# A change to a kernel

A Trainium2 kernel in Tile for eight cores. Each change is traced through the code before it is run; then its result is given, and at the end why.

## The inputs

From the reference program:

~~~python
kernel_name = 'mk_prb_d1_jaxref_r4_f24f47'
~~~

The reference program's inputs, by name, type and shape, before any split over the cores:

~~~text
L0_attn_x: bfloat16 [16, 1024, 256]
L0_attn_w_qkv: bfloat16 [768, 256]
L0_attn_b_qkv: bfloat16 [768]
L0_attn_w_out: bfloat16 [256, 256]
L0_attn_b_out: bfloat16 [256]
L0_ffn_base_w: bfloat16 [256, 256]
L0_ffn_base_b: bfloat16 [256]
L0_ffn_lora_A: bfloat16 [256, 8]
L0_ffn_lora_B: bfloat16 [8, 8, 256]
L0_ffn_router_w: bfloat16 [8, 256]
L0_ffn_router_b: bfloat16 [8]
~~~

## The kernel

This version passes the check below.

~~~python
from collections import deque
import ml_dtypes
import numpy as np
import concourse.bass as bass
from concourse import mybir
F32 = mybir.dt.float32
BF = mybir.dt.bfloat16
AF = mybir.ActivationFunctionType
ALU = mybir.AluOpType
AX = mybir.AxisListType
PSUM = bass.MemoryType.PSUM
T, D, H, DH = 1024, 256, 16, 16
NBLK = T // 128
SWAP32 = [i ^ 1 for i in range(32)]
def input_shard_spec():
    return {"L0_attn_x": (("core_a", "core_b", "hbm"), None, None)}
def _rope_tables():
    inv = (1.0 / 10000.0 ** (np.arange(0, DH, 2, dtype=np.float32) / np.float32(DH))).astype(np.float32)
    ang = np.arange(T, dtype=np.float32)[None, :] * inv[:, None]
    cos, sin = np.cos(ang), np.sin(ang)
    ct = np.zeros((128, T), np.float32)
    st = np.zeros((128, T), np.float32)
    for p in range(128):
        i = (p % DH) // 2
        ct[p] = cos[i]
        st[p] = -sin[i] if p % 2 == 0 else sin[i]
    return ct.astype(ml_dtypes.bfloat16), st.astype(ml_dtypes.bfloat16)
def head_of(g, i):
    t, v = g // 2, g % 2
    return 8 * t + 2 * i + v
class K:
    pass
def kernel(tc, ins, outs):
    nc = tc.nc
    out = outs[0]
    x = ins["L0_attn_x"]
    ct_np, st_np = _rope_tables()
    ct_d = nc.inline_tensor(ct_np, name="rope_cos")
    st_d = nc.inline_tensor(st_np, name="rope_sin")
    id_d = nc.inline_tensor(np.eye(128, dtype=np.float32).astype(ml_dtypes.bfloat16), name="ident")
    msk = np.zeros((128, 2), np.float32)
    for p in range(128):
        msk[p, (p // DH) % 2] = 1.0
    mk_d = nc.inline_tensor(msk, name="headmask")
    ET = mybir.EngineType
    with (
        tc.tile_pool(name="const", bufs=1) as cp,
        tc.tile_pool(name="work", bufs=2) as wp,
        tc.tile_pool(name="prp", bufs=3) as prp,
        tc.tile_pool(name="pp", bufs=7) as ppool,
        tc.tile_pool(name="psS", bufs=3, space=PSUM) as psS,
        tc.tile_pool(name="psA", bufs=1, space=PSUM) as psA,
        tc.tile_pool(name="psM", bufs=1, space=PSUM) as psM,
        nc.allow_low_precision(reason="bf16 activations"),
        tc.manual_schedule(engines={ET.PE, ET.Activation, ET.DVE, ET.Pool, ET.SP}),
    ):
        xs = cp.tile([128, 16, D], BF, name="xs")
        xv = x.rearrange("b (k p) f -> p (b k) f", p=128)
        wq_raw = cp.tile([128, 6, D], BF, name="wq_raw")
        wqv = ins["L0_attn_w_qkv"].rearrange("(t p) d -> p t d", p=128)
        ident = cp.tile([128, 128], BF, name="ident")
        ct = cp.tile([128, T], BF, name="ct")
        st = cp.tile([128, T], BF, name="st")
        hm = cp.tile([128, 2], F32, name="hm")
        bqk_b = cp.tile([128, 4], BF, name="bqk_b")
        bv = cp.tile([128, D], BF, name="bv")
        br = cp.tile([128, 8], BF, name="br")
        wo_raw = cp.tile([128, 2, D], BF, name="wo_raw")
        bw_raw = cp.tile([128, 2, D], BF, name="bw_raw")
        AR = cp.tile([128, 2, 16], BF, name="AR")
        rw_raw = cp.tile([8, D], BF, name="rw_raw")
        Bm_raw = cp.tile([64, D], BF, name="Bm_raw")
        bo2 = cp.tile([1, 2, D], BF, name="bo2")
        nc.gpsimd.memset(ident[:], 1.0)
        nc.gpsimd.affine_select(
            ident[:], ident[:], pattern=[[1, 128]], compare_op=ALU.is_equal, fill=0.0, base=0, channel_multiplier=-1
        )
        nc.sync.dma_start(out=xs[:, 0:2, :], in_=xv[:, 0:2, :])
        nc.scalar.dma_start(out=wq_raw[:, 0:4, :], in_=wqv[:, 0:4, :])
        nc.sync.dma_start(out=ct[:], in_=ct_d[:, :])
        with nc.allow_non_contiguous_dma(reason="tiny bias"):
            nc.scalar.dma_start(
                out=bqk_b[:], in_=ins["L0_attn_b_qkv"][0:512].rearrange("(t p) -> p t", p=128)
            )
        nc.sync.dma_start(out=st[:], in_=st_d[:, :])
        nc.scalar.dma_start(out=hm[:], in_=mk_d[:, :])
        nc.sync.dma_start(out=xs[:, 2:4, :], in_=xv[:, 2:4, :])
        nc.sync.dma_start(out=wq_raw[:, 4:6, :], in_=wqv[:, 4:6, :])
        nc.sync.dma_start(out=bv[:], in_=ins["L0_attn_b_qkv"][512:768].partition_broadcast(128))
        for c in range(1, 4):
            nc.sync.dma_start(out=xs[:, 4 * c : 4 * c + 4, :], in_=xv[:, 4 * c : 4 * c + 4, :])
        nc.sync.dma_start(out=wo_raw[:], in_=ins["L0_attn_w_out"].rearrange("(t p) d -> p t d", p=128))
        nc.sync.dma_start(out=bw_raw[:], in_=ins["L0_ffn_base_w"].rearrange("(t p) d -> p t d", p=128))
        nc.sync.dma_start(out=rw_raw[:], in_=ins["L0_ffn_router_w"][:, :])
        nc.sync.dma_start(out=AR[:, :, 0:8], in_=ins["L0_ffn_lora_A"].rearrange("(k p) r -> p k r", p=128))
        nc.sync.dma_start(out=Bm_raw[:], in_=ins["L0_ffn_lora_B"].rearrange("e r d -> (e r) d"))
        nc.sync.dma_start(out=br[:], in_=ins["L0_ffn_router_b"][:].partition_broadcast(128))
        nc.sync.dma_start(out=bo2[:, 0, :], in_=ins["L0_attn_b_out"][:].unsqueeze(0))
        nc.sync.dma_start(out=bo2[:, 1, :], in_=ins["L0_ffn_base_b"][:].unsqueeze(0))
        eps = 1e-5
        half = cp.tile([128, 4], F32, name="half")
        nc.gpsimd.memset(half[:], -0.5)
        B = []
        for b in range(2):
            k = K()
            k.xnT = cp.tile([128, 2, T], BF, name=f"xnT{b}")
            k.mv = cp.tile([128, 8, 2], F32, name=f"mv{b}")
            k.rstd = cp.tile([128, 8], F32, name=f"rstd{b}")
            k.KT = [cp.tile([128, T], BF, name=f"KT{b}{t}") for t in range(2)]
            k.Q = [[cp.tile([128, T], BF, name=f"Q{b}{t}{v}") for v in range(2)] for t in range(2)]
            k.V = cp.tile([128, 8, H, 32], BF, name=f"V{b}")
            k.zT = cp.tile([65, T], BF, name=f"zT{b}")
            k.pre = [None] * 2
            B.append(k)
        On = [cp.tile([128, 16, 32], BF, name=f"On{i}") for i in range(2)]
        mine = cp.tile([128, 16, D], BF, name="mine")
        every = cp.tile([128, 8, 16, D], BF, name="every")
        WT = cp.tile([128, 2, 768], BF, name="WT")
        WTs = cp.tile([128, 2, 512], BF, name="WTs")
        bqk = cp.tile([128, 4], F32, name="bqk")
        bqks = cp.tile([128, 4], F32, name="bqks")
        baseT = cp.tile([128, 2, D], BF, name="baseT")
        Wo = cp.tile([128, 4, D], BF, name="Wo")
        Bm = cp.tile([65, D], BF, name="Bm")
        wpad = cp.tile([128, 2, 4, 4, 32], BF, name="wpad")
        def ln_stats(b, js):
            k = B[b]
            for j in js:
                stt = wp.tile([128, 6], F32, name="bn")
                nc.vector.bn_stats(stt[:], xs[:, 8 * b + j, :])
                nc.vector.bn_aggr(k.mv[:, j, :], stt[:])
        def ln_rstd(b, j0, n):
            k = B[b]
            vs = wp.tile([128, 4], F32, name="vs")
            nc.gpsimd.tensor_scalar(vs[:, 0:n], k.mv[:, j0 : j0 + n, 1], eps, None, ALU.add)
            nc.gpsimd.tensor_tensor(k.rstd[:, j0 : j0 + n], vs[:, 0:n], half[:, 0:n], ALU.pow)
        def ln_apply(b, j, o):
            k = B[b]
            nc.vector.tensor_scalar(
                o, xs[:, 8 * b + j, :], k.mv[:, j, 0:1], k.rstd[:, j : j + 1], ALU.subtract, ALU.mult
            )
        def ln_seg(b, j0, n):
            k = B[b]
            xn = wp.tile([128, 4, D], BF, name="xn")
            ln_stats(b, range(j0, j0 + n // 2))
            yield 200 * n
            ln_stats(b, range(j0 + n // 2, j0 + n))
            ln_rstd(b, j0, n)
            yield 200 * n
            for j in range(n):
                ln_apply(b, j0 + j, xn[:, j, :])
            yield 260 * n
            for j1 in range(0, n, 2):
                ps = psM.tile([128, 2, 512], BF, name="M")
                for j in range(2):
                    for kt in range(2):
                        nc.tensor.transpose(
                            ps[:, kt, 128 * j : 128 * j + 128],
                            xn[:, j1 + j, 128 * kt : 128 * kt + 128],
                            ident[:],
                        )
                a = 128 * (j0 + j1)
                nc.vector.tensor_copy(k.xnT[:, :, a : a + 256], ps[:, :, 0:256])
                yield 600
        def qk_mm(b, j0, n, t, isk, swapped, p):
            k = B[b]
            col = 128 * t + (256 if isk else 0)
            w = WTs if swapped else WT
            for kt in range(2):
                nc.tensor.matmul(
                    p,
                    lhsT=w[:, kt, col : col + 128],
                    rhs=k.xnT[:, kt, 128 * j0 : 128 * (j0 + n)],
                    start=kt == 0,
                    stop=kt == 1,
                )
        def qk_seg(b, j0, n, t, isk):
            k = B[b]
            bi = (2 if isk else 0) + t
            sl = slice(128 * j0, 128 * (j0 + n))
            w = 128 * n
            p1 = psM.tile([128, 512], F32, name="M")
            qk_mm(b, j0, n, t, isk, False, p1[:, 0:w])
            t1 = wp.tile([128, 512], BF, name="t1")
            nc.vector.scalar_tensor_tensor(
                t1[:, 0:w], p1[:, 0:w], bqk[:, bi : bi + 1], ct[:, sl], ALU.add, ALU.mult
            )
            yield 200 * n
            p2 = psM.tile([128, 512], F32, name="M")
            qk_mm(b, j0, n, t, isk, True, p2[:, 0:w])
            t2 = wp.tile([128, 512], BF, name="t2")
            nc.vector.scalar_tensor_tensor(
                t2[:, 0:w], p2[:, 0:w], bqks[:, bi : bi + 1], st[:, sl], ALU.add, ALU.mult
            )
            if isk:
                nc.vector.tensor_tensor(k.KT[t][:, sl], t1[:, 0:w], t2[:, 0:w], ALU.add)
            else:
                nc.vector.tensor_tensor(t1[:, 0:w], t1[:, 0:w], t2[:, 0:w], ALU.add)
                for v in range(2):
                    nc.gpsimd.tensor_scalar(k.Q[t][v][:, sl], t1[:, 0:w], hm[:, v : v + 1], None, ALU.mult)
            yield 260 * n
        def v_pair(b, j0):
            k = B[b]
            ps = psM.tile([128, 2, D], F32, name="M")
            for jj in range(2):
                j = j0 + jj
                for kt in range(2):
                    nc.tensor.matmul(
                        ps[:, jj, :],
                        lhsT=k.xnT[:, kt, 128 * j : 128 * j + 128],
                        rhs=WT[:, kt, 512:768],
                        start=kt == 0,
                        stop=kt == 1,
                    )
            nc.vector.tensor_tensor(
                k.V[:, j0 : j0 + 2, :, 0:16],
                ps[:].rearrange("p j (h d) -> p j h d", h=H),
                bv[:].rearrange("p (h d) -> p h d", h=H).unsqueeze(1).broadcast_to([128, 2, H, DH]),
                ALU.add,
            )
            yield 750
        def prep_rest():
            nc.gpsimd.memset(wpad[:], 0.0)
            for g in range(4):
                t, v = g // 2, g % 2
                src = wo_raw[:].rearrange("p n (t i v d) -> p n t i v d", t=2, i=4, v=2)[:, :, t, :, v, :]
                nc.gpsimd.tensor_copy(wpad[:, :, g, :, 0:16], src)
            bps = psM.tile([128, 2, 512], BF, name="M")
            for kt in range(2):
                for n in range(2):
                    nc.tensor.transpose(
                        bps[:, kt, 128 * n : 128 * n + 128], bw_raw[:, n, 128 * kt : 128 * kt + 128], ident[:]
                    )
                nc.tensor.transpose(
                    bps[:, kt, 256:264], rw_raw[:, 128 * kt : 128 * kt + 128], ident[0:8, 0:8]
                )
            nc.vector.tensor_copy(baseT[:], bps[:, :, 0:256])
            nc.vector.tensor_copy(AR[:, :, 8:16], bps[:, :, 256:264])
            yield 800
            ops = psM.tile([128, 4, D], BF, name="M")
            for g in range(4):
                for n in range(2):
                    nc.tensor.transpose(
                        ops[:, g, 128 * n : 128 * n + 128],
                        wpad[:, n, g, :, :].rearrange("p i d -> p (i d)"),
                        ident[:],
                    )
            nc.vector.tensor_copy(Wo[:], ops[:])
            yield 1100
            nc.vector.tensor_scalar(Bm[0:64, :], Bm_raw[:], 2.0, None, ALU.mult)
            nc.vector.tensor_tensor(Bm[64:65, :], bo2[:, 0, :], bo2[:, 1, :], ALU.add)
            yield 400
        def ffn(b):
            k = B[b]
            ps = psM.tile([128, 8, 16], F32, name="M")
            for j in range(8):
                for kt in range(2):
                    nc.tensor.matmul(
                        ps[:, j, :],
                        lhsT=k.xnT[:, kt, 128 * j : 128 * j + 128],
                        rhs=AR[:, kt, :],
                        start=kt == 0,
                        stop=kt == 1,
                    )
            lg = wp.tile([128, 8, 8], F32, name="lg")
            mid = wp.tile([128, 8, 8], F32, name="mid")
            nc.vector.tensor_tensor(
                lg[:], ps[:, :, 8:16], br[:].unsqueeze(1).broadcast_to([128, 8, 8]), ALU.add
            )
            nc.vector.tensor_copy(mid[:], ps[:, :, 0:8])
            mx = wp.tile([128, 8], F32, name="mx")
            nc.vector.tensor_reduce(mx[:], lg[:], AX.X, ALU.max)
            nc.vector.tensor_tensor(lg[:], lg[:], mx[:].unsqueeze(2).broadcast_to([128, 8, 8]), ALU.subtract)
            yield 800
            ge = wp.tile([128, 8, 8], F32, name="ge")
            nc.scalar.activation(ge[:], lg[:], AF.Exp)
            yield 0
            yield 1700
            sm = wp.tile([128, 8], F32, name="sm")
            nc.vector.tensor_reduce(sm[:], ge[:], AX.X, ALU.add)
            nc.vector.reciprocal(sm[:], sm[:])
            gb = wp.tile([128, 8, 8], BF, name="gb")
            nc.vector.tensor_tensor(gb[:], ge[:], sm[:].unsqueeze(2).broadcast_to([128, 8, 8]), ALU.mult)
            z = wp.tile([128, 8, 64], BF, name="z")
            nc.vector.tensor_tensor(
                z[:].rearrange("p j (e r) -> p j e r", e=8),
                gb[:].unsqueeze(3).broadcast_to([128, 8, 8, 8]),
                mid[:].unsqueeze(2).broadcast_to([128, 8, 8, 8]),
                ALU.mult,
            )
            yield 1200
            zp = psM.tile([64, 1024], BF, name="M")
            for j in range(8):
                nc.tensor.transpose(zp[:, 128 * j : 128 * j + 128], z[:, j, :], ident[:])
            nc.vector.tensor_copy(k.zT[0:64, :], zp[:])
            yield 1100
            for j in range(8):
                ps = psM.tile([128, D], F32, name="M")
                tk = slice(128 * j, 128 * j + 128)
                for kt in range(2):
                    nc.tensor.matmul(
                        ps[:], lhsT=k.xnT[:, kt, tk], rhs=baseT[:, kt, :], start=kt == 0, stop=False
                    )
                nc.tensor.matmul(ps[:], lhsT=k.zT[:, tk], rhs=Bm[:], start=False, stop=True)
                if j % 4 == 0:
                    k.pre[j // 4] = prp.tile([128, 4, D], F32, name="pre")
                nc.vector.tensor_tensor(k.pre[j // 4][:, j % 4, :], ps[:], xs[:, 8 * b + j, :], ALU.add)
                yield 600
        def oproj(b, OT, j):
            k = B[b]
            ps = psM.tile([128, D], F32, name="M")
            off = 128 * (j % 4)
            for g in range(4):
                nc.tensor.matmul(
                    ps[:],
                    lhsT=OT[g][:, off : off + 128],
                    rhs=Wo[:, g, :],
                    start=g == 0,
                    stop=g == 3,
                )
            nc.vector.tensor_tensor(mine[:, 8 * b + j, :], ps[:], k.pre[j // 4][:, j % 4, :], ALU.add)
            yield 700
        ov = out.rearrange("(r b) (k p) f -> p r (b k) f", b=2, p=128)
        def send(cc, si, lo, n):
            inc = cc.remote_dma_broadcast_einops(
                every[:, :, lo : lo + n, :],
                mine[:, lo : lo + n, :],
                remote_sem=cc.sems[si],
                repeat="R p b f -> S p R b f",
            )
            cc.wait_inc(cc.sems[si], inc, acquire=[every[:, :, lo : lo + n, :]])
        def store(lo, n, engs):
            for r in range(8):
                engs[r % len(engs)].dma_start(out=ov[:, r, lo : lo + n, :], in_=every[:, r, lo : lo + n, :])
        misc = deque()
        done = set()
        budget = [0.0]
        def add(key, cost, gen):
            misc.append([key, cost, gen])
        def step():
            try:
                return next(misc[0][2])
            except StopIteration:
                done.add(misc.popleft()[0])
                return 0
        def pump(amount):
            budget[0] = min(budget[0] + amount, 1500.0)
            while misc and budget[0] > 0:
                budget[0] -= step()
        def need(keys):
            while misc and any(m[0] in keys for m in misc):
                step()
        def drain(gen):
            for _ in gen:
                pass
        def load():
            return sum(m[1] for m in misc)
        SEGS = [[(0, 2), (2, 2), (4, 4)], [(0, 4), (4, 4)]]
        def add_seg(b, j0, n, what):
            for it in what:
                if it == "ln":
                    add(("ln", b, j0), 660 * n + 300 * n, ln_seg(b, j0, n))
                elif it[0] == "v":
                    for jj in range(0, n, 2):
                        add(("v", b, j0), 750, v_pair(b, j0 + jj))
                else:
                    t = int(it[1])
                    add((it[0], b, j0, t), 460 * n, qk_seg(b, j0, n, t, it[0] == "k"))
        def keys_s(b, q0, w, t):
            r = []
            for j0, n in SEGS[b]:
                if 128 * j0 < q0 + w:
                    r.append(("k", b, j0, t))
                    if 128 * (j0 + n) > q0:
                        r.append(("q", b, j0, t))
            return r
        def keys_v(b, jmax):
            return [("v", b, j0) for j0, n in SEGS[b] if j0 <= jmax]
        def units(q0, w):
            pcs = []
            for j in range((q0 + w) // 128):
                qs = max(q0, 128 * j)
                pcs.append((j, qs - q0, q0 + w - qs))
            res = []
            rest = pcs[:]
            while rest:
                first = rest.pop(0)
                cur, tot = [first], first[2]
                for p in rest[:]:
                    if tot + p[2] <= 512:
                        cur.append(p)
                        tot += p[2]
                        rest.remove(p)
                co, lst = 0, []
                for (j, qo, ww) in cur:
                    lst.append((j, qo, co, ww))
                    co += ww
                res.append(lst)
            return res
        pend = deque()
        def flush_pv(n):
            while len(pend) > n:
                pend.popleft()()
        def normalize(acc, q0, w, OT, g):
            nb = w // 32
            t1 = wp.tile([128, 16, 32], F32, name="nt")
            nc.vector.transpose(t1[:, 0:nb, :].rearrange("p a b -> p (a b)"), acc[:, 0:w])
            rc = wp.tile([128, 16], F32, name="rc")
            nc.vector.reciprocal(rc[:, 0:nb], t1[:, 0:nb, 16])
            o = On[g % 2]
            nc.vector.tensor_tensor(
                o[:, 0:nb, 0:16],
                t1[:, 0:nb, 0:16],
                rc[:, 0:nb].unsqueeze(2).broadcast_to([128, nb, 16]),
                ALU.mult,
            )
            if g not in OT:
                OT[g] = wp.tile([128, 512], BF, name=f"OT{g}")
            lo = q0 % 512
            nc.vector.transpose(OT[g][:, lo : lo + w], o[:, 0:nb, :].rearrange("p a b -> p (a b)"))
        def group(b, q0, w, g, rate, OT):
            k = B[b]
            t, v = g // 2, g % 2
            need(keys_s(b, q0, w, t))
            spec = units(q0, w)
            accbox = []
            nun = len(spec)
            for ui, pieces in enumerate(spec):
                W = sum(p[3] for p in pieces)
                Ps = []
                for pr in range(2):
                    heads = (2 * pr, 2 * pr + 1)
                    s = psS.tile([128, 2, 512], F32, name="S")
                    for (j, qo, co, ww) in pieces:
                        for hi, i in enumerate(heads):
                            nc.tensor.matmul(
                                s[:, hi, co : co + ww],
                                lhsT=k.KT[t][32 * i : 32 * i + 32, 128 * j : 128 * j + 128],
                                rhs=k.Q[t][v][32 * i : 32 * i + 32, q0 + qo : q0 + qo + ww],
                                start=True,
                                stop=True,
                                tile_position=(32 * i, 0),
                            )
                    P = ppool.tile([128, 2, 512], BF, name="P")
                    nc.scalar.activation(P[:, :, 0:W], s[:, :, 0:W], AF.Exp, scale=0.25)
                    for (j, qo, co, ww) in pieces:
                        if 128 * j >= q0:
                            nc.gpsimd.affine_select(
                                P[:, :, co : co + 128],
                                P[:, :, co : co + 128],
                                pattern=[[0, 2], [1, 128]],
                                compare_op=ALU.is_ge,
                                fill=0.0,
                                base=0,
                                channel_multiplier=-1,
                            )
                    Ps.append(P)
                def pv(ui=ui, pieces=pieces, Ps=Ps):
                    if ui == 0:
                        accbox.append(psA.tile([128, 512], F32, name="A"))
                    acc = accbox[0]
                    for pi, (j, qo, co, ww) in enumerate(pieces):
                        for i in range(4):
                            h = head_of(g, i)
                            nc.tensor.matmul(
                                acc[32 * i : 32 * i + 32, qo : qo + ww],
                                lhsT=k.V[:, j, h, :],
                                rhs=Ps[i // 2][:, i % 2, co : co + ww],
                                start=ui == 0 and pi == 0,
                                stop=ui == nun - 1 and pi == len(pieces) - 1,
                                tile_position=(0, 32 * i),
                                skip_group_check=True,
                            )
                    if ui == nun - 1:
                        normalize(acc, q0, w, OT, g)
                pv.norm = ui == nun - 1
                pv.v = keys_v(b, max(p[0] for p in pieces))
                pend.append(pv)
                r = rate * W / 512.0
                if len(pend) > 2:
                    need(pend[0].v)
                    if not pend[0].norm:
                        pump(r / 2)
                        r = r / 2
                flush_pv(2)
                pump(r)
        k0 = B[0]
        ln_stats(0, range(2))
        ln_rstd(0, 0, 2)
        xn = wp.tile([128, 4, D], BF, name="xn")
        for j in range(2):
            ln_apply(0, j, xn[:, j, :])
        wps = psS.tile([128, 2, 1024], BF, name="S")
        def wt_transpose(ts):
            for t in ts:
                for kt in range(2):
                    nc.tensor.transpose(
                        wps[:, kt, 128 * t : 128 * t + 128], wq_raw[:, t, 128 * kt : 128 * kt + 128], ident[:]
                    )
        def wt_evac(t):
            def two(ap):
                return ap[:, :, 0:512].rearrange("p k (s c) -> p k s c", s=2)[:, :, :, 128 * t : 128 * t + 128]
            nc.scalar.copy(two(WT), two(wps))
            sv = two(wps).rearrange("p k s (a two) -> p k s a two", two=2)
            dv = two(WTs).rearrange("p k s (a two) -> p k s a two", two=2)
            for kt in range(2):
                nc.scalar.copy(dv[:, kt, :, :, 0], sv[:, kt, :, :, 1])
                nc.scalar.copy(dv[:, kt, :, :, 1], sv[:, kt, :, :, 0])
        wt_transpose((0, 2, 1, 3))
        wt_evac(0)
        nc.gpsimd.tensor_copy(bqk[:], bqk_b[:])
        nc.vector.stream_shuffle(bqks[:], bqk[:], SWAP32)
        nc.gpsimd.memset(k0.V[:, 0:2, :, 16:32], 1.0)
        xp = [psM.tile([128, 512], BF, name="M"), psA.tile([128, 512], BF, name="A")]
        for j in range(2):
            for kt in range(2):
                nc.tensor.transpose(
                    xp[kt][:, 128 * j : 128 * j + 128], xn[:, j, 128 * kt : 128 * kt + 128], ident[:]
                )
        nc.vector.tensor_copy(k0.xnT[:, 0, 0:256], xp[0][:, 0:256])
        nc.scalar.copy(k0.xnT[:, 1, 0:256], xp[1][:, 0:256])
        s1 = psS.tile([128, 2, 512], F32, name="S")
        s2 = psS.tile([128, 2, 512], F32, name="S")
        a1 = psA.tile([128, 512], F32, name="A")
        a2 = psM.tile([128, 512], F32, name="M")
        pq = (s1[:, 0, 0:256], s2[:, 0, 0:256])
        pk = (a1[:, 0:256], a2[:, 0:256])
        for isk, (p1, p2) in ((False, pq), (True, pk)):
            qk_mm(0, 0, 2, 0, isk, False, p1)
            qk_mm(0, 0, 2, 0, isk, True, p2)
        for isk, (p1, p2) in ((False, pq), (True, pk)):
            bi = 2 if isk else 0
            t1 = wp.tile([128, 512], BF, name="t1")
            t2 = wp.tile([128, 512], BF, name="t2")
            nc.vector.scalar_tensor_tensor(
                t1[:, 0:256], p1, bqk[:, bi : bi + 1], ct[:, 0:256], ALU.add, ALU.mult
            )
            nc.scalar.activation(t2[:, 0:256], p2, AF.Identity, bias=bqks[:, bi : bi + 1])
            nc.vector.tensor_tensor(t2[:, 0:256], t2[:, 0:256], st[:, 0:256], ALU.mult)
            if isk:
                nc.vector.tensor_tensor(k0.KT[0][:, 0:256], t1[:, 0:256], t2[:, 0:256], ALU.add)
            else:
                nc.vector.tensor_tensor(t1[:, 0:256], t1[:, 0:256], t2[:, 0:256], ALU.add)
                for v in range(2):
                    nc.gpsimd.tensor_scalar(
                        k0.Q[0][v][:, 0:256], t1[:, 0:256], hm[:, v : v + 1], None, ALU.mult
                    )
        wt_evac(1)
        wt_transpose((4, 5))
        nc.scalar.copy(WT[:, :, 512:768], wps[:, :, 512:768])
        for o in On:
            nc.gpsimd.memset(o[:], 0.0)
        nc.gpsimd.memset(k0.V[:, 2:8, :, 16:32], 1.0)
        with tc.collective(replica_groups=[list(range(8))], shared_outs=[every[:]], sems=5) as cc:
            def ndu(q0, w):
                return sum(sum(p[3] for p in u) for u in units(q0, w)) / 512.0 * 4
            def run_chunk(b, q0, w, OT, extra=0, hook=None):
                rate = (load() + extra) / ndu(q0, w)
                for g in range(4):
                    group(b, q0, w, g, rate, OT)
                    if hook is not None:
                        hook(g)
            def send_item(key, si, lo, n):
                def gen():
                    yield 2500
                    send(cc, si, lo, n)
                    store(lo, n, [nc.sync])
                    yield 0
                add(key, 2500, gen())
            OTs = [{} for _ in range(6)]
            add_seg(0, 0, 2, ["v", "k1", "q1"])
            add_seg(0, 2, 2, ["ln", "k0", "q0", "v"])
            run_chunk(0, 0, 256, OTs[0])
            add_seg(0, 2, 2, ["k1", "q1"])
            add_seg(0, 4, 4, ["ln", "k0", "q0"])
            run_chunk(0, 256, 256, OTs[0])
            for b in range(2):
                nc.gpsimd.memset(B[b].zT[64:65, :], 1.0)
            nc.gpsimd.memset(B[1].V[:, :, :, 16:32], 1.0)
            add_seg(0, 4, 4, ["v", "k1", "q1"])
            add_seg(1, 0, 4, ["ln"])
            add_seg(1, 4, 4, ["ln", "k0", "q0", "v"])
            add_seg(1, 0, 4, ["k0", "v"])
            add("prep", 2300, prep_rest())
            add(("ffn", 0), 11000, ffn(0))
            run_chunk(0, 512, 512, OTs[1], extra=-5000)
            add_seg(1, 0, 4, ["k1"])
            add_seg(1, 4, 4, ["k1", "q1"])
            for j in range(2):
                add(("o", 0, j), 700, oproj(0, OTs[0], j))
            for j in range(2, 4):
                add(("o", 0, j), 700, oproj(0, OTs[0], j))
            send_item(("s", 0), 0, 0, 4)
            def hook1(g):
                if g == 0:
                    for j in range(4, 8):
                        add(("o", 0, j), 700, oproj(0, OTs[1], j))
                    send_item(("s", 1), 1, 4, 4)
                    add(("ffn", 1), 11000, ffn(1))
                    add_seg(1, 0, 4, ["q0", "q1"])
            run_chunk(1, 512, 512, OTs[2], extra=19000, hook=hook1)
            def hook2(g):
                if g == 0:
                    for j in range(4, 8):
                        add(("o", 1, j), 700, oproj(1, OTs[2], j))
                    send_item(("s", 2), 2, 12, 4)
            run_chunk(1, 0, 384, OTs[3], extra=5300, hook=hook2)
            def hook3(g):
                if g == 0:
                    need([m[0] for m in misc])
                if g == 2:
                    for j in range(3):
                        drain(oproj(1, OTs[3], j))
                if g == 3:
                    send(cc, 3, 8, 3)
                    store(8, 3, [nc.sync])
            run_chunk(1, 384, 128, OTs[3], hook=hook3)
            flush_pv(0)
            drain(oproj(1, OTs[3], 3))
            send(cc, 4, 11, 1)
            store(11, 1, [nc.sync, nc.scalar])
~~~

## The check

Each version is built for the chip and then run in the instruction-level simulator with its race detector on. The run must end, and the outputs must be finite and agree with the reference within bounds. A version can fail by a data race, a semaphore race, a deadlock, NaN or inf, wrong values, a read of memory that it has not written, or a refusal by the build. The simulator fills memory that was never written with NaN and refuses most reads of bytes that still belong to an earlier tile. Tile gives a tile its slot at its first write; tiles of one tag take their slots in the order in which the code first writes them, while other ready work may be reordered; a deadlock over slots is found when the kernel is built.

## Change 1, to the kernel above

~~~diff
--- before.py
+++ after.py
@@ -1,4 +1,5 @@
 from collections import deque
+from contextlib import ExitStack
 import ml_dtypes
 import numpy as np
 import concourse.bass as bass
@@ -48,12 +49,19 @@
         tc.tile_pool(name="work", bufs=2) as wp,
         tc.tile_pool(name="prp", bufs=3) as prp,
         tc.tile_pool(name="pp", bufs=7) as ppool,
-        tc.tile_pool(name="psS", bufs=3, space=PSUM) as psS,
         tc.tile_pool(name="psA", bufs=1, space=PSUM) as psA,
-        tc.tile_pool(name="psM", bufs=1, space=PSUM) as psM,
+        ExitStack() as pstack,
         nc.allow_low_precision(reason="bf16 activations"),
         tc.manual_schedule(engines={ET.PE, ET.Activation, ET.DVE, ET.Pool, ET.SP}),
     ):
+        ps = K()
+        def open_psum(ns, nm):
+            pstack.close()
+            ps.S = pstack.enter_context(tc.tile_pool(name=f"psS{ns}", bufs=ns, space=PSUM))
+            ps.M = pstack.enter_context(tc.tile_pool(name=f"psM{nm}", bufs=nm, space=PSUM))
+        def mtile(shape, dt):
+            return ps.M.tile(shape, dt, name="M")
+        open_psum(2, 3)
         xs = cp.tile([128, 16, D], BF, name="xs")
         xv = x.rearrange("b (k p) f -> p (b k) f", p=128)
         wq_raw = cp.tile([128, 6, D], BF, name="wq_raw")
@@ -139,29 +147,32 @@
             nc.vector.tensor_scalar(
                 o, xs[:, 8 * b + j, :], k.mv[:, j, 0:1], k.rstd[:, j : j + 1], ALU.subtract, ALU.mult
             )
-        def ln_seg(b, j0, n):
+        def ln_seg(b, j0, n, early=False):
             k = B[b]
             xn = wp.tile([128, 4, D], BF, name="xn")
             ln_stats(b, range(j0, j0 + n // 2))
-            yield 200 * n
+            yield "d", 200 * n
             ln_stats(b, range(j0 + n // 2, j0 + n))
             ln_rstd(b, j0, n)
-            yield 200 * n
+            yield "d", 200 * n
+            for j in range(n // 2):
+                ln_apply(b, j0 + j, xn[:, j, :])
+            yield "d", 130 * n
+            for j in range(n // 2, n):
+                ln_apply(b, j0 + j, xn[:, j, :])
+            yield "d", 130 * n
+            pt = mtile([128, 2, 512], BF)
             for j in range(n):
-                ln_apply(b, j0 + j, xn[:, j, :])
-            yield 260 * n
-            for j1 in range(0, n, 2):
-                ps = psM.tile([128, 2, 512], BF, name="M")
-                for j in range(2):
-                    for kt in range(2):
-                        nc.tensor.transpose(
-                            ps[:, kt, 128 * j : 128 * j + 128],
-                            xn[:, j1 + j, 128 * kt : 128 * kt + 128],
-                            ident[:],
-                        )
-                a = 128 * (j0 + j1)
-                nc.vector.tensor_copy(k.xnT[:, :, a : a + 256], ps[:, :, 0:256])
-                yield 600
+                for kt in range(2):
+                    nc.tensor.transpose(
+                        pt[:, kt, 128 * j : 128 * j + 128], xn[:, j, 128 * kt : 128 * kt + 128], ident[:]
+                    )
+            dst = k.xnT[:, :, 128 * j0 : 128 * (j0 + n)]
+            if early:
+                nc.scalar.copy(dst, pt[:, :, 0 : 128 * n])
+            else:
+                nc.vector.tensor_copy(dst, pt[:, :, 0 : 128 * n])
+            yield "p", 0 if early else 280 * n
         def qk_mm(b, j0, n, t, isk, swapped, p):
             k = B[b]
             col = 128 * t + (256 if isk else 0)
@@ -174,19 +185,19 @@
                     start=kt == 0,
                     stop=kt == 1,
                 )
-        def qk_seg(b, j0, n, t, isk):
+        def qk_seg(b, j0, n, t, isk, early=False):
             k = B[b]
             bi = (2 if isk else 0) + t
             sl = slice(128 * j0, 128 * (j0 + n))
             w = 128 * n
-            p1 = psM.tile([128, 512], F32, name="M")
+            p1 = mtile([128, 512], F32)
             qk_mm(b, j0, n, t, isk, False, p1[:, 0:w])
             t1 = wp.tile([128, 512], BF, name="t1")
             nc.vector.scalar_tensor_tensor(
                 t1[:, 0:w], p1[:, 0:w], bqk[:, bi : bi + 1], ct[:, sl], ALU.add, ALU.mult
             )
-            yield 200 * n
-            p2 = psM.tile([128, 512], F32, name="M")
+            yield "p", 170 * n
+            p2 = mtile([128, 512], F32)
             qk_mm(b, j0, n, t, isk, True, p2[:, 0:w])
             t2 = wp.tile([128, 512], BF, name="t2")
             nc.vector.scalar_tensor_tensor(
@@ -197,16 +208,19 @@
             else:
                 nc.vector.tensor_tensor(t1[:, 0:w], t1[:, 0:w], t2[:, 0:w], ALU.add)
                 for v in range(2):
-                    nc.gpsimd.tensor_scalar(k.Q[t][v][:, sl], t1[:, 0:w], hm[:, v : v + 1], None, ALU.mult)
-            yield 260 * n
+                    if early:
+                        nc.scalar.activation(k.Q[t][v][:, sl], t1[:, 0:w], AF.Copy, scale=hm[:, v : v + 1])
+                    else:
+                        nc.vector.tensor_scalar(k.Q[t][v][:, sl], t1[:, 0:w], hm[:, v : v + 1], None, ALU.mult)
+            yield "p", 250 * n
         def v_pair(b, j0):
             k = B[b]
-            ps = psM.tile([128, 2, D], F32, name="M")
+            pt = mtile([128, 2, D], F32)
             for jj in range(2):
                 j = j0 + jj
                 for kt in range(2):
                     nc.tensor.matmul(
-                        ps[:, jj, :],
+                        pt[:, jj, :],
                         lhsT=k.xnT[:, kt, 128 * j : 128 * j + 128],
                         rhs=WT[:, kt, 512:768],
                         start=kt == 0,
@@ -214,18 +228,19 @@
                     )
             nc.vector.tensor_tensor(
                 k.V[:, j0 : j0 + 2, :, 0:16],
-                ps[:].rearrange("p j (h d) -> p j h d", h=H),
+                pt[:].rearrange("p j (h d) -> p j h d", h=H),
                 bv[:].rearrange("p (h d) -> p h d", h=H).unsqueeze(1).broadcast_to([128, 2, H, DH]),
                 ALU.add,
             )
-            yield 750
+            yield "p", 600
         def prep_rest():
             nc.gpsimd.memset(wpad[:], 0.0)
             for g in range(4):
                 t, v = g // 2, g % 2
                 src = wo_raw[:].rearrange("p n (t i v d) -> p n t i v d", t=2, i=4, v=2)[:, :, t, :, v, :]
                 nc.gpsimd.tensor_copy(wpad[:, :, g, :, 0:16], src)
-            bps = psM.tile([128, 2, 512], BF, name="M")
+            yield "d", 3000
+            bps = mtile([128, 2, 512], BF)
             for kt in range(2):
                 for n in range(2):
                     nc.tensor.transpose(
@@ -236,8 +251,8 @@
                 )
             nc.vector.tensor_copy(baseT[:], bps[:, :, 0:256])
             nc.vector.tensor_copy(AR[:, :, 8:16], bps[:, :, 256:264])
-            yield 800
-            ops = psM.tile([128, 4, D], BF, name="M")
+            yield "p", 400
+            ops = mtile([128, 4, D], BF)
             for g in range(4):
                 for n in range(2):
                     nc.tensor.transpose(
@@ -246,17 +261,17 @@
                         ident[:],
                     )
             nc.vector.tensor_copy(Wo[:], ops[:])
-            yield 1100
+            yield "p", 1100
             nc.vector.tensor_scalar(Bm[0:64, :], Bm_raw[:], 2.0, None, ALU.mult)
             nc.vector.tensor_tensor(Bm[64:65, :], bo2[:, 0, :], bo2[:, 1, :], ALU.add)
-            yield 400
+            yield "d", 400
         def ffn(b):
             k = B[b]
-            ps = psM.tile([128, 8, 16], F32, name="M")
+            pt = mtile([128, 8, 16], F32)
             for j in range(8):
                 for kt in range(2):
                     nc.tensor.matmul(
-                        ps[:, j, :],
+                        pt[:, j, :],
                         lhsT=k.xnT[:, kt, 128 * j : 128 * j + 128],
                         rhs=AR[:, kt, :],
                         start=kt == 0,
@@ -265,17 +280,16 @@
             lg = wp.tile([128, 8, 8], F32, name="lg")
             mid = wp.tile([128, 8, 8], F32, name="mid")
             nc.vector.tensor_tensor(
-                lg[:], ps[:, :, 8:16], br[:].unsqueeze(1).broadcast_to([128, 8, 8]), ALU.add
-            )
-            nc.vector.tensor_copy(mid[:], ps[:, :, 0:8])
+                lg[:], pt[:, :, 8:16], br[:].unsqueeze(1).broadcast_to([128, 8, 8]), ALU.add
+            )
+            nc.vector.tensor_copy(mid[:], pt[:, :, 0:8])
             mx = wp.tile([128, 8], F32, name="mx")
             nc.vector.tensor_reduce(mx[:], lg[:], AX.X, ALU.max)
             nc.vector.tensor_tensor(lg[:], lg[:], mx[:].unsqueeze(2).broadcast_to([128, 8, 8]), ALU.subtract)
-            yield 800
+            yield "p", 500
             ge = wp.tile([128, 8, 8], F32, name="ge")
             nc.scalar.activation(ge[:], lg[:], AF.Exp)
-            yield 0
-            yield 1700
+            yield "d", 1700
             sm = wp.tile([128, 8], F32, name="sm")
             nc.vector.tensor_reduce(sm[:], ge[:], AX.X, ALU.add)
             nc.vector.reciprocal(sm[:], sm[:])
@@ -288,38 +302,47 @@
                 mid[:].unsqueeze(2).broadcast_to([128, 8, 8, 8]),
                 ALU.mult,
             )
-            yield 1200
-            zp = psM.tile([64, 1024], BF, name="M")
+            yield "d", 800
+            zp = mtile([64, 1024], BF)
             for j in range(8):
                 nc.tensor.transpose(zp[:, 128 * j : 128 * j + 128], z[:, j, :], ident[:])
             nc.vector.tensor_copy(k.zT[0:64, :], zp[:])
-            yield 1100
-            for j in range(8):
-                ps = psM.tile([128, D], F32, name="M")
-                tk = slice(128 * j, 128 * j + 128)
-                for kt in range(2):
+            yield "p", 1100
+            for j2 in range(4):
+                pt = mtile([128, 2, D], F32)
+                for jj in range(2):
+                    j = 2 * j2 + jj
+                    tk = slice(128 * j, 128 * j + 128)
+                    for kt in range(2):
+                        nc.tensor.matmul(
+                            pt[:, jj, :], lhsT=k.xnT[:, kt, tk], rhs=baseT[:, kt, :], start=kt == 0, stop=False
+                        )
+                    nc.tensor.matmul(pt[:, jj, :], lhsT=k.zT[:, tk], rhs=Bm[:], start=False, stop=True)
+                if j2 % 2 == 0:
+                    k.pre[j2 // 2] = prp.tile([128, 4, D], F32, name="pre")
+                o = 2 * (j2 % 2)
+                nc.vector.tensor_tensor(
+                    k.pre[j2 // 2][:, o : o + 2, :], pt[:], xs[:, 8 * b + 2 * j2 : 8 * b + 2 * j2 + 2, :], ALU.add
+                )
+                yield "p", 640
+        def oproj(b, OT, j, n):
+            k = B[b]
+            pt = mtile([128, 2, D], F32)
+            o = j % 4
+            for jj in range(n):
+                off = 128 * (o + jj)
+                for g in range(4):
                     nc.tensor.matmul(
-                        ps[:], lhsT=k.xnT[:, kt, tk], rhs=baseT[:, kt, :], start=kt == 0, stop=False
+                        pt[:, jj, :],
+                        lhsT=OT[g][:, off : off + 128],
+                        rhs=Wo[:, g, :],
+                        start=g == 0,
+                        stop=g == 3,
                     )
-                nc.tensor.matmul(ps[:], lhsT=k.zT[:, tk], rhs=Bm[:], start=False, stop=True)
-                if j % 4 == 0:
-                    k.pre[j // 4] = prp.tile([128, 4, D], F32, name="pre")
-                nc.vector.tensor_tensor(k.pre[j // 4][:, j % 4, :], ps[:], xs[:, 8 * b + j, :], ALU.add)
-                yield 600
-        def oproj(b, OT, j):
-            k = B[b]
-            ps = psM.tile([128, D], F32, name="M")
-            off = 128 * (j % 4)
-            for g in range(4):
-                nc.tensor.matmul(
-                    ps[:],
-                    lhsT=OT[g][:, off : off + 128],
-                    rhs=Wo[:, g, :],
-                    start=g == 0,
-                    stop=g == 3,
-                )
-            nc.vector.tensor_tensor(mine[:, 8 * b + j, :], ps[:], k.pre[j // 4][:, j % 4, :], ALU.add)
-            yield 700
+            nc.vector.tensor_tensor(
+                mine[:, 8 * b + j : 8 * b + j + n, :], pt[:, 0:n, :], k.pre[j // 4][:, o : o + n, :], ALU.add
+            )
+            yield "p", 640
         ov = out.rearrange("(r b) (k p) f -> p r (b k) f", b=2, p=128)
         def send(cc, si, lo, n):
             inc = cc.remote_dma_broadcast_einops(
@@ -335,37 +358,41 @@
         misc = deque()
         done = set()
         budget = [0.0]
-        def add(key, cost, gen):
-            misc.append([key, cost, gen])
+        def add(key, gen):
+            misc.append([key, gen, None])
         def step():
+            m = misc[0]
             try:
-                return next(misc[0][2])
+                return next(m[1])
             except StopIteration:
                 done.add(misc.popleft()[0])
-                return 0
-        def pump(amount):
+                return None
+        def pump(np_, amount):
             budget[0] = min(budget[0] + amount, 1500.0)
-            while misc and budget[0] > 0:
-                budget[0] -= step()
+            while misc and budget[0] > 0 and np_ > 0:
+                r = step()
+                if r is None:
+                    continue
+                budget[0] -= r[1]
+                if r[0] == "p":
+                    np_ -= 1
         def need(keys):
             while misc and any(m[0] in keys for m in misc):
                 step()
         def drain(gen):
             for _ in gen:
                 pass
-        def load():
-            return sum(m[1] for m in misc)
         SEGS = [[(0, 2), (2, 2), (4, 4)], [(0, 4), (4, 4)]]
-        def add_seg(b, j0, n, what):
+        def add_seg(b, j0, n, what, early=False):
             for it in what:
                 if it == "ln":
-                    add(("ln", b, j0), 660 * n + 300 * n, ln_seg(b, j0, n))
+                    add(("ln", b, j0), ln_seg(b, j0, n, early))
                 elif it[0] == "v":
                     for jj in range(0, n, 2):
-                        add(("v", b, j0), 750, v_pair(b, j0 + jj))
+                        add(("v", b, j0), v_pair(b, j0 + jj))
                 else:
                     t = int(it[1])
-                    add((it[0], b, j0, t), 460 * n, qk_seg(b, j0, n, t, it[0] == "k"))
+                    add((it[0], b, j0, t), qk_seg(b, j0, n, t, it[0] == "k", early))
         def keys_s(b, q0, w, t):
             r = []
             for j0, n in SEGS[b]:
@@ -415,6 +442,7 @@
                 ALU.mult,
             )
             if g not in OT:
+                need(OT.get("after", ()))
                 OT[g] = wp.tile([128, 512], BF, name=f"OT{g}")
             lo = q0 % 512
             nc.vector.transpose(OT[g][:, lo : lo + w], o[:, 0:nb, :].rearrange("p a b -> p (a b)"))
@@ -430,7 +458,7 @@
                 Ps = []
                 for pr in range(2):
                     heads = (2 * pr, 2 * pr + 1)
-                    s = psS.tile([128, 2, 512], F32, name="S")
+                    s = ps.S.tile([128, 2, 512], F32, name="S")
                     for (j, qo, co, ww) in pieces:
                         for hi, i in enumerate(heads):
                             nc.tensor.matmul(
@@ -476,21 +504,24 @@
                 pv.norm = ui == nun - 1
                 pv.v = keys_v(b, max(p[0] for p in pieces))
                 pend.append(pv)
-                r = rate * W / 512.0
                 if len(pend) > 2:
                     need(pend[0].v)
                     if not pend[0].norm:
-                        pump(r / 2)
-                        r = r / 2
-                flush_pv(2)
-                pump(r)
+                        pump(rate[0], rate[1])
+                        flush_pv(2)
+                    else:
+                        flush_pv(2)
+                        budget[0] -= rate[2]
+                        pump(rate[0], rate[1])
+                else:
+                    pump(rate[0], rate[1])
         k0 = B[0]
         ln_stats(0, range(2))
         ln_rstd(0, 0, 2)
         xn = wp.tile([128, 4, D], BF, name="xn")
         for j in range(2):
             ln_apply(0, j, xn[:, j, :])
-        wps = psS.tile([128, 2, 1024], BF, name="S")
+        wps = ps.S.tile([128, 2, 1024], BF, name="S")
         def wt_transpose(ts):
             for t in ts:
                 for kt in range(2):
@@ -511,7 +542,7 @@
         nc.gpsimd.tensor_copy(bqk[:], bqk_b[:])
         nc.vector.stream_shuffle(bqks[:], bqk[:], SWAP32)
         nc.gpsimd.memset(k0.V[:, 0:2, :, 16:32], 1.0)
-        xp = [psM.tile([128, 512], BF, name="M"), psA.tile([128, 512], BF, name="A")]
+        xp = [mtile([128, 512], BF), mtile([128, 512], BF)]
         for j in range(2):
             for kt in range(2):
                 nc.tensor.transpose(
@@ -519,12 +550,8 @@
                 )
         nc.vector.tensor_copy(k0.xnT[:, 0, 0:256], xp[0][:, 0:256])
         nc.scalar.copy(k0.xnT[:, 1, 0:256], xp[1][:, 0:256])
-        s1 = psS.tile([128, 2, 512], F32, name="S")
-        s2 = psS.tile([128, 2, 512], F32, name="S")
-        a1 = psA.tile([128, 512], F32, name="A")
-        a2 = psM.tile([128, 512], F32, name="M")
-        pq = (s1[:, 0, 0:256], s2[:, 0, 0:256])
-        pk = (a1[:, 0:256], a2[:, 0:256])
+        pq = [mtile([128, 512], F32)[:, 0:256] for _ in range(2)]
+        pk = [mtile([128, 512], F32)[:, 0:256] for _ in range(2)]
         for isk, (p1, p2) in ((False, pq), (True, pk)):
             qk_mm(0, 0, 2, 0, isk, False, p1)
             qk_mm(0, 0, 2, 0, isk, True, p2)
@@ -542,9 +569,7 @@
             else:
                 nc.vector.tensor_tensor(t1[:, 0:256], t1[:, 0:256], t2[:, 0:256], ALU.add)
                 for v in range(2):
-                    nc.gpsimd.tensor_scalar(
-                        k0.Q[0][v][:, 0:256], t1[:, 0:256], hm[:, v : v + 1], None, ALU.mult
-                    )
+                    nc.scalar.activation(k0.Q[0][v][:, 0:256], t1[:, 0:256], AF.Copy, scale=hm[:, v : v + 1])
         wt_evac(1)
         wt_transpose((4, 5))
         nc.scalar.copy(WT[:, :, 512:768], wps[:, :, 512:768])
@@ -552,70 +577,71 @@
             nc.gpsimd.memset(o[:], 0.0)
         nc.gpsimd.memset(k0.V[:, 2:8, :, 16:32], 1.0)
         with tc.collective(replica_groups=[list(range(8))], shared_outs=[every[:]], sems=5) as cc:
-            def ndu(q0, w):
-                return sum(sum(p[3] for p in u) for u in units(q0, w)) / 512.0 * 4
-            def run_chunk(b, q0, w, OT, extra=0, hook=None):
-                rate = (load() + extra) / ndu(q0, w)
+            def run_chunk(b, q0, w, OT, rate, hook=None):
                 for g in range(4):
                     group(b, q0, w, g, rate, OT)
+                    print("DBG", b, q0, g, [m[0] for m in misc])
                     if hook is not None:
                         hook(g)
             def send_item(key, si, lo, n):
                 def gen():
-                    yield 2500
+                    yield "d", 2500
                     send(cc, si, lo, n)
                     store(lo, n, [nc.sync])
-                    yield 0
-                add(key, 2500, gen())
-            OTs = [{} for _ in range(6)]
-            add_seg(0, 0, 2, ["v", "k1", "q1"])
-            add_seg(0, 2, 2, ["ln", "k0", "q0", "v"])
-            run_chunk(0, 0, 256, OTs[0])
-            add_seg(0, 2, 2, ["k1", "q1"])
-            add_seg(0, 4, 4, ["ln", "k0", "q0"])
-            run_chunk(0, 256, 256, OTs[0])
+                    yield "d", 0
+                add(key, gen())
+            OTs = [{} for _ in range(4)]
+            OTs[2]["after"] = [("o", 0, 0), ("o", 0, 2)]
+            OTs[3]["after"] = [("o", 0, 4), ("o", 0, 6)]
+            add_seg(0, 0, 2, ["v", "k1", "q1"], True)
+            add_seg(0, 2, 2, ["ln", "k0", "q0", "v"], True)
+            run_chunk(0, 0, 256, OTs[0], (2, 2500, 0))
+            add_seg(0, 2, 2, ["k1", "q1"], True)
+            add_seg(0, 4, 4, ["ln", "k0", "q0"], True)
+            run_chunk(0, 256, 256, OTs[0], (2, 2500, 0))
+            need(keys_s(0, 512, 512, 0))
+            open_psum(3, 1)
             for b in range(2):
                 nc.gpsimd.memset(B[b].zT[64:65, :], 1.0)
             nc.gpsimd.memset(B[1].V[:, :, :, 16:32], 1.0)
             add_seg(0, 4, 4, ["v", "k1", "q1"])
             add_seg(1, 0, 4, ["ln"])
-            add_seg(1, 4, 4, ["ln", "k0", "q0", "v"])
+            add_seg(1, 4, 4, ["ln", "k0", "q0"])
             add_seg(1, 0, 4, ["k0", "v"])
-            add("prep", 2300, prep_rest())
-            add(("ffn", 0), 11000, ffn(0))
-            run_chunk(0, 512, 512, OTs[1], extra=-5000)
+            add_seg(1, 4, 4, ["v"])
             add_seg(1, 0, 4, ["k1"])
             add_seg(1, 4, 4, ["k1", "q1"])
-            for j in range(2):
-                add(("o", 0, j), 700, oproj(0, OTs[0], j))
-            for j in range(2, 4):
-                add(("o", 0, j), 700, oproj(0, OTs[0], j))
+            add("prep", prep_rest())
+            add(("ffn", 0), ffn(0))
+            run_chunk(0, 512, 512, OTs[1], (1, 1400, 1000))
+            for j in (0, 2):
+                add(("o", 0, j), oproj(0, OTs[0], j, 2))
             send_item(("s", 0), 0, 0, 4)
             def hook1(g):
                 if g == 0:
-                    for j in range(4, 8):
-                        add(("o", 0, j), 700, oproj(0, OTs[1], j))
+                    for j in (4, 6):
+                        add(("o", 0, j), oproj(0, OTs[1], j, 2))
                     send_item(("s", 1), 1, 4, 4)
-                    add(("ffn", 1), 11000, ffn(1))
+                    add(("ffn", 1), ffn(1))
                     add_seg(1, 0, 4, ["q0", "q1"])
-            run_chunk(1, 512, 512, OTs[2], extra=19000, hook=hook1)
+            run_chunk(1, 512, 512, OTs[2], (1, 1400, 1000), hook=hook1)
             def hook2(g):
                 if g == 0:
-                    for j in range(4, 8):
-                        add(("o", 1, j), 700, oproj(1, OTs[2], j))
+                    for j in (4, 6):
+                        add(("o", 1, j), oproj(1, OTs[2], j, 2))
                     send_item(("s", 2), 2, 12, 4)
-            run_chunk(1, 0, 384, OTs[3], extra=5300, hook=hook2)
+            run_chunk(1, 0, 384, OTs[3], (1, 1400, 0), hook=hook2)
             def hook3(g):
                 if g == 0:
                     need([m[0] for m in misc])
                 if g == 2:
-                    for j in range(3):
-                        drain(oproj(1, OTs[3], j))
+                    drain(oproj(1, OTs[3], 0, 2))
+                    drain(oproj(1, OTs[3], 2, 1))
                 if g == 3:
                     send(cc, 3, 8, 3)
                     store(8, 3, [nc.sync])
-            run_chunk(1, 384, 128, OTs[3], hook=hook3)
+            run_chunk(1, 384, 128, OTs[3], (1, 1400, 0), hook=hook3)
             flush_pv(0)
-            drain(oproj(1, OTs[3], 3))
+            drain(oproj(1, OTs[3], 3, 1))
             send(cc, 4, 11, 1)
             store(11, 1, [nc.sync, nc.scalar])
~~~

### Trace

1. Hunks in diff order.
 - The `psS`/`psM` pools become `ExitStack() as pstack` with `open_psum`, first (2, 3), later (3, 1). `mtile` serves tag "M".
 - `ln_seg` fills one PSUM tile for n blocks; its evacuation goes to ACT when `early`.
 - `qk_seg` moves the Q masking from Pool to ACT or DVE.
 - `ln_seg`, `v_pair`, `ffn` and `oproj` rename `ps` to `pt`. `ffn` and `oproj` handle two blocks per bank.
 - The queue uses `("p"|"d", cost)` pairs, and `pump` takes a count and an amount.
 - `normalize` gains `need(OT.get("after", ()))`.
 - The prologue's `xp`, `pq` and `pk` all come from "M".
 - Chunks get fixed rates and a `print`. `OTs` has four entries. `open_psum(3, 1)` comes after the second chunk.

2. PSUM space. A bank is 2 KiB per partition. "S" is [128, 2, 512] F32, 4096 bytes, two banks; `wps` at 2·1024 BF is the same. "M" shapes: [128,2,512] BF 2048, [128,512] F32 2048, [64,1024] BF 2048, [128,2,D] F32 2048, [128,4,D] BF 2048; [128,8,16] F32 and [128,512] BF are smaller. First phase: 1 + 2·2 + 3 = 8 banks. Second: 1 + 3·2 + 1 = 8. Both fill PSUM exactly.

3. Names. Does any function assign a local `ps` that hides `ps = K()`? `ln_seg`, `v_pair`, `ffn` and `oproj` all assign `pt`; `prep_rest` uses `bps` and `ops`. `load`, `ndu` and `extra` have no callers left. `OTs[0..3]` are the only indices used. `yield "p", 0 if early else 280 * n` parses as a pair.

4. Prologue slots, three for "M". First writes: `xp[0]` slot 0, `xp[1]` slot 1, `pq[0]` slot 2, `pq[1]` slot 0 after the DVE copy of `xp[0]`, `pk[0]` slot 1 after `nc.scalar.copy(k0.xnT[:, 1, 0:256], ...)`, `pk[1]` slot 2 after the last reader of `pq[0]`. That reader is the q `scalar_tensor_tensor`, written later in the code than the `pk[1]` matmul. Does this close a cycle? The DVE operation needs `pq[0]`, whose matmuls precede `pk[1]` on PE, plus `bqk`, `ct` and a fresh `t1`. Nothing there waits for `pk[1]`, and the DVE's preceding work is the `xnT` copy. PE waits on DVE, DVE on an earlier PE write: no cycle. From PE, ACT's read of `pq[1]` likewise needs only earlier work.

5. "S" with two slots. `wps` holds one slot until `nc.scalar.copy(WT[:, :, 512:768], ...)`, emitted before the first group. The first score tile takes the other slot, the second takes the slot freed by that copy. Every later score tile waits for an earlier Exp. Closed.

6. Reopening pools. Can a tile from the old pools be used after `open_psum(3, 1)`? `need(keys_s(0, 512, 512, 0))` lists k(0,0,0), k(0,2,0), k(0,4,0), q(0,4,0). The last item queued is `q0` of segment (0,4), so the queue is drained. Each generator also finishes its PSUM reads before its yield. `pend` still holds two `pv` closures, but they touch `psA` and the `P` tiles; `psA` stays open. The order of closing is M, then S, above A: last in, first out. New banks overlap old ones, and all old accessors are already emitted, so waits only point backward.

7. Operands. `AF.Copy, scale=hm[:, v:v+1]` has an F32 [128,1] scale in SBUF and bf16 data; the Trainium skill's ScalarE page gives scale as an immediate or a per-partition pointer. `nc.vector.tensor_scalar` with `hm` is an ordinary DVE scalar. The ACT copy of `pt` reads bf16 PSUM and writes SBUF, which the PSUM page allows.

8. Accumulation in shared banks. `oproj` runs jj=0 with g 0..3, then jj=1 with `start` at g=0. Does the second start damage the first sum? The Trainium skill's PSUM page says the flag clears bits over the bank, not data, and group 0 is complete by then; its bytes stay. `ffn` runs its three-matmul groups sequentially as well.

9. `ffn` and `oproj` indices. `j2` = 0: `pre[0]` rows 0:2, `xs` 8b..8b+2. `j2` = 1: rows 2:4. `j2` = 3: `pre[1]` rows 2:4, `xs` 8b+6..8b+8. `oproj(0, ., 6, 2)`: o = 2, `mine` 6:8. Tail: (0,2) gives `mine` 8:10, (2,1) gives 10:11, (3,1) gives 11:12; `send` of 8..10 and 11 matches. s0 covers 0:4, s1 4:8, s2 12:16, each behind its `oproj` items in the queue.

10. `OT` slots, two per tag. OTs[2] reuses OTs[0]'s slots, so its readers o(0,0) and o(0,2) must be emitted first. They are added before the (1,512) chunk and `normalize` calls `need` on them. The norms left over from (0,512) write OTs[1], which has no "after". OTs[3] reuses OTs[1]: o(0,4) and o(0,6) are added by `hook1` at g=0. Chunk (1,512) has units j0..j4 at 512, then 384+128, then 256, seven units, so g3 of (0,512) is normalized before that hook. Re-entrancy: no generator calls `need`, so a step cannot re-enter itself.

11. `pre`, three slots. The fourth tile (second of `ffn(1)`) needs the first one's readers, o(0,0) and o(0,2), ahead of `ffn(1)` in the FIFO. Closed.

12. Producers before reads. `need(pend[0].v)` precedes every flush in a group, so V is written. Chunk (0,0,256): g=2 forces k1/q1 of (0,0). Chunk (1,0,384) needs q0/q1 of (1,0), added in `hook1`. `prep` precedes `ffn(0)`, so `AR`, `baseT` and `Bm` are written; the `zT` row 64 memset precedes too. In the last chunk `hook3` at g=0 drains the queue; by g=2 `pend` holds g1 and g2 of that chunk, so columns 0:384 of OTs[3] are written for all four groups.

13. Forecast. No fault stands. The riskiest access is the PE write of `pk[1]` waiting for a later-written DVE reader, closed by that reader waiting for nothing from `pk[1]`. The pool swap inside the collective comes next, closed by the drained queue and the yields placed after evacuation. A pass is expected.

Verdict before the run: it passes the check (chance of passing: 80 in 100).

### Result

The version passed the check.

## Why change 1 passed

A near version deadlocked:

~~~text
concourse.bass_interp.DeadlockException: Deadlock detected!
Tile OT0_1688 (needed by I-1689, InstStreamTranspose from kernel.py::447) is waiting for a slot of tag 'OT0' (without tag= or offset=, a tile's tag is its name) of pool 'work' (bufs=2); all of that tag's slots are held by OT0_367, OT0_998.
Tile M_1708 (needed by I-1709, InstMatmult from kernel.py::317) is waiting for a slot of tag 'M' (without tag= or offset=, a tile's tag is its name) of pool 'psM1' (bufs=1); all of that tag's slots are held by M_1690.
If the tiles on a line above must be live at the same time, raise bufs= for their tag or give some of them another tag.
[cut]
~~~

From that version to this one:

~~~diff
--- before.py
+++ after.py
@@ -443,4 +443,5 @@
             )
             if g not in OT:
+                need(OT.get("after", ()))
                 OT[g] = wp.tile([128, 512], BF, name=f"OT{g}")
             lo = q0 % 512
@@ -580,4 +581,5 @@
                 for g in range(4):
                     group(b, q0, w, g, rate, OT)
+                    print("DBG", b, q0, g, [m[0] for m in misc])
                     if hook is not None:
                         hook(g)
@@ -590,4 +592,6 @@
                 add(key, gen())
             OTs = [{} for _ in range(4)]
+            OTs[2]["after"] = [("o", 0, 0), ("o", 0, 2)]
+            OTs[3]["after"] = [("o", 0, 4), ("o", 0, 6)]
             add_seg(0, 0, 2, ["v", "k1", "q1"], True)
             add_seg(0, 2, 2, ["ln", "k0", "q0", "v"], True)
~~~

The place most able to break is `OT[g] = wp.tile([128, 512], BF, name=f"OT{g}")` in `normalize`. Pool `work` gives each `OT` tag two slots, so the tile of `OTs[2]` takes the slot of `OTs[0]`, whose last readers are the `oproj` items keyed `("o", 0, 0)` and `("o", 0, 2)`. Those sit in `misc`, and the change paces that queue with fixed rates.

The near version had no `need(OT.get("after", ()))`. Its message shows `OT0_1688`, wanted by the transpose I-1689, waiting while `OT0_367` and `OT0_998` (likely those of `OTs[0]` and `OTs[1]`) hold both slots. `M_1708` waits for `M_1690`, which holds the only slot of tag `M` in `psM1`. Likely the reader of `M_1690` stands behind I-1689 on the Vector engine, and the matmuls that release `OT0_367` stand on TensorE behind I-1709. That closes the cycle.

In this version `need` emits both readers, and everything ahead of them in the queue, before the new tile's first write. `OTs[3]["after"]` does the same for the slots of `OTs[1]`. The rule, a slot is reused only after its tile's readers and those must not stand, or wait for work that stands, behind the waiting write, comes from the code and the message.

The kernel before the change has the same unguarded allocation. There the pace `rate = (load() + extra) / ndu(q0, w)` likely emitted those readers early enough.

On a chip. No chip run of this version is shown, and a pass in the simulator leaves that open.

The trace in hindsight. The forecast was right. Step 10 decided it: it saw two slots per `OT` tag, named o(0,0) and o(0,2) as readers to emit first, and checked that the keys are queued before `need` asks for them. It did not follow the second half of the cycle, through the single "M" slot of the second phase, which the near version's message shows. Recounts agree: 8 banks in each phase, seven units for (1,512), one unit per group for (1,384,128).

No step rested on left-out lines. The result settles the doubts of steps 4, 5, 6 and 11 about build-time slot cycles and the pool swap, for the build and simulator only.

To carry over. When deferred work is re-paced in a kernel with a fixed issue order, check for each rotating tag that the last readers of the tile being replaced are emitted before the new tile's first write, or at least neither stand nor wait for work that stands behind it, especially when they also need a single-slot PSUM tag.
